# A change to a kernel

A Trainium2 kernel in raw Bass. Each change is traced through the code before it is run; then its result is given, and at the end why.

## The inputs

From the reference program:

~~~python
kernel_name = 'mk_decoder_preln_d1_seqx_r8_fc4bb7'
~~~

The reference program's inputs, by name, type and shape:

~~~text
x: float32 [32, 128, 128]
ctx_1024: float32 [32, 77, 128]
L0_attn_Wq: float32 [128, 128]
L0_attn_bq: float32 [128]
L0_attn_Wk: float32 [128, 128]
L0_attn_bk: float32 [128]
L0_attn_Wv: float32 [128, 128]
L0_attn_bv: float32 [128]
L0_attn_Wo: float32 [128, 128]
L0_attn_bo: float32 [128]
L0_attn_m: float32 [16]
L0_xattn_fm_w: float32 [8, 8]
L0_xattn_fm_b: float32 [8]
L0_xattn_fc_w: float32 [128, 256]
L0_xattn_fc_b: float32 [128]
L0_ffn_router_w: float32 [16, 128]
L0_ffn_gate_up_proj: float32 [16, 128, 256]
L0_ffn_down_proj: float32 [16, 128, 128]
L0_ffn_shared_gate_w: float32 [512, 128]
L0_ffn_shared_up_w: float32 [512, 128]
L0_ffn_shared_down_w: float32 [128, 512]
~~~

## The kernel

This version passes the check below. Parts that the changes do not touch are left out, as marked.

~~~python
import math
from contextlib import ExitStack
import concourse.bass as bass
from concourse import mybir
ALU = mybir.AluOpType
ACT = mybir.ActivationFunctionType
AX = mybir.AxisListType
F32 = mybir.dt.float32
BF16 = mybir.dt.bfloat16
I32 = mybir.dt.int32
U32 = mybir.dt.uint32
P = 128
HEADS, HD = 16, 8
EX = 2 * HD
HALF = HEADS // 2
LN_EPS, L2_EPS = 1e-5, 1e-12
PARTS = 3
Q_PART = (0, 0, 0, 1, 1, 2)
K_PART = (0, 1, 2, 0, 1, 0)
Q_RUNS = ((0, 0, 3), (3, 1, 2), (5, 2, 1))
K_RUNS = ((0, 0, 3), (3, 0, 2), (5, 0, 1))
ROWS = len(Q_PART) * EX
SHIFT_ROWS = ROWS + PARTS
def decoder_layer(nc, t, out):
    B, S, D = t["x"].shape
    KEYS = t["ctx_1024"].shape[1]
    EXPERTS, _, FF3 = t["expert_w"].shape
    FF = FF3 // 3
    SF = t["shared_gateT"].shape[1]
    CH = SF // P
    TOK = B * S
    JP = 4
    NG = B // JP
    GT = JP * S
    JK = JP * KEYS
    JA = 2
    NA = B // JA
    NBUF = 4
    RING = 8
    TILES = TOK // P + EXPERTS
    SLOTS = TILES * P
    ROW = D + 4
    assert S == D == P and FF == P and HEADS * HD == D and GT == 512
    SCORE_SCALE = float(D) ** -0.5
    UNITS = ((0, 6), (6, 11), (11, 16))
    with ExitStack() as ctx:
        def sb(name, shape, dt=F32):
            return ctx.enter_context(nc.sbuf_tensor(name, shape, dt))
        def arena(name, size):
            start = nc.sbuf_base
            ctx.enter_context(nc.sbuf_tensor(name, [P, size // 4], F32))
            def phase():
                at = [start]
                def place(n, shape, dt=F32):
                    tile = nc.alloc_sbuf_tensor_at(n, shape, dt, offset=at[0])
                    words = 1
                    for d in shape[1:]:
                        words *= d
                    at[0] += -(-words * mybir.dt.size(dt) // 32) * 32
                    assert at[0] <= start + size, (n, at[0] - start)
                    return tile
                return place
            return phase
        def sem(name):
            return ctx.enter_context(nc.semaphore(name))
        bank = [ctx.enter_context(nc.psum_tensor(f"bank{i}", [P, 512], F32)) for i in range(8)]
        qparts = nc.dram_tensor("qparts", (HEADS, EX, PARTS, TOK), BF16).ap()
        kparts = nc.dram_tensor("kparts", (PARTS, EX, HEADS, B * KEYS), BF16).ap()
        sorted_in = nc.dram_tensor("sorted_in", (SLOTS, ROW), F32).ap()
        routed = nc.dram_tensor("routed", (TOK + SLOTS, D), F32).ap()
        ident = sb("ident_s", [P, P])
        ident_b = sb("ident_b", [P, P], BF16)
        headmask = sb("headmask_s", [P, P])
# ... lines 74 to 76 left out
        before = sb("before_b", [P, P], BF16)
# ... lines 78 to 101 left out
        xT = sb("xT", [P, TOK])
        vals = sb("vals", [KEYS, B, HEADS, EX + 1])
        stats3 = sb("stats3", [P, B, 6])
        mv = sb("mv", [P, B, 2])
        std = sb("std", [P, B])
        rstd = sb("rstd", [P, B])
        xn = [sb(f"xn{i}", [P, JP, D]) for i in range(2)]
        s = {}
        for n in ("const_in", "weights_in", "fill_set", "carried", "filled", "cast", "map_ready", "esc", "esc_dve",
                  "inv_ready", "stat1", "mean1", "std1", "rstd1", "bias1", "xn1", "xT1p", "xT1", "qkvp", "qkv1",
                  "sq1", "ss1", "nrm1", "nmax1", "rn1", "qkn1", "qTp", "qT1", "kvp", "mt1", "mwp", "mw1", "yp",
                  "xb1", "x1", "stat2", "mean2", "std2", "rstd2", "bias2", "xn2", "xT2p", "xT2", "zqp", "qf", "qhi",
                  "qres", "qmid", "qlo", "ctxTp", "ctxT", "zkp", "kf", "khi", "kres", "kmid", "klo", "vp", "v_ready",
                  "ap", "amax", "neg", "mhi", "mres", "mmid", "mlo", "mTp", "mT", "bp", "expd", "avp", "avs",
                  "ones_rows", "set", "v_cur", "tavp", "rden", "avn", "t2p", "t2", "fcp", "x2", "stat3", "mean3",
                  "xb2", "std3", "xn3", "h_kept", "hTp", "hT", "lgp", "lgT", "lgtp", "lg", "r_step", "oh", "rankp",
                  "escore", "sc_ready", "pos", "rows", "scat", "etile", "gup", "silu", "act", "downp", "x3", "tTp",
                  "tT", "tgup", "tsilu", "tact", "tyd", "ty", "res_add", "res_out"):
            s[n] = sem(n)
        x_in = [sem(f"x_in{i}") for i in range(2)]
        c_in = [sem(f"c_in{i}") for i in range(2)]
        parts_in = [sem(f"parts_in{i}") for i in range(NBUF)]
        m_in = [sem(f"m_in{i}") for i in range(NBUF)]
        q_sent = [[sem(f"q_sent{par}_{hf}") for hf in range(2)] for par in range(2)]
        k_sent = [[sem(f"k_sent{par}_{hf}") for hf in range(2)] for par in range(2)]
        t_in = [sem(f"t_in{i}") for i in range(RING)]
        t_out = [sem(f"t_out{i}") for i in range(RING)]
        y_in = [sem(f"y_in{i}") for i in range(2)]
        def seqs(tile, g, n=JP):
            return tile[:, bass.ds(g * n, n)]
        def is_first(g):
            return isinstance(g, int) and g == 0
        def wait_on_copy(v, semaphore, value):
            v.wait_ge(semaphore, value)
            v.tensor_copy(carrier[:], eps[:])
        CONSTS = [(ident, "ident"), (headmask, "headmask"), (signs, "signs"), (signcol, "signcol"),
                  (before_f, "before"), (expert_no, "expert_no"), (tile_no, "tile_no"), (token_no, "token_no"), (slot_no, "slot_no"),
# ... lines 139 to 141 left out
        ROWS_BCAST = [(bqkv[:, 0:D], "L0_attn_bq"), (bqkv[:, D:2 * D], "L0_attn_bk"),
                      (bqkv[:, 2 * D:3 * D], "L0_attn_bv"), (bo[:], "L0_attn_bo"), (fcb[:], "L0_xattn_fc_b")]
        LATE = [(fcw, "fc_wT"), (rw, "router_wT"), (sg, "shared_gateT"), (su, "shared_upT"), (sd, "shared_downT")]
        def ap_of(a):
            return a if isinstance(a, bass.AP) else a[:]
        def sp_phase0(sp):
            sp.dma_start(xs[:, 0:JP], x_seq(0)).then_inc(x_in[0], 16)
            for dst, name in CONSTS:
                sp.dma_start(ap_of(dst), t[name]).then_inc(s["const_in"], 16)
            for dst, name in ROWS_BCAST:
                sp.dma_start(dst, t[name].rearrange("(o f) -> o f", o=1).broadcast_to([P, D])).then_inc(s["const_in"], 16)
        N_CONST = 16 * (len(CONSTS) + len(ROWS_BCAST))
        def dve_phase0(v):
            v.memset(eps[:], LN_EPS)
            v.memset(ones_b[:], 1.0)
            v.memset(vals[:], 1.0).then_inc(s["set"], 1)
            v.wait_ge(s["const_in"], N_CONST)
            v.tensor_copy(ident_b[:], ident[:]).then_inc(s["cast"], 1)
            v.tensor_copy(before[:], before_f[:]).then_inc(s["cast"], 1)
            v.tensor_tensor(map_w[:], map_w[:], signs[:], ALU.mult).then_inc(s["map_ready"], 1)
# ... lines 162 to 166 left out
        def act_phase0(a):
            a.wait_ge(s["const_in"], N_CONST)
            a.activation(inv_scale[:, 0:1], m_col[:], ACT.Exp, scale=-1.0).then_inc(s["esc"], 1)
            a.wait_ge(s["esc_dve"], 2)
            a.activation(inv_scale[:, 3:4], inv_scale[:, 2:3], ACT.Exp, scale=-math.log(float(S))).then_inc(s["inv_ready"], 1)
        def x_seq(g):
            return t["x"][bass.ds(g * JP, JP)].rearrange("b p f -> p b f")
        qkv = [sb(f"qkv{i}", [P, JP, 3 * D]) for i in range(2)]
        ctx_s = [sb(f"ctx{i}", [KEYS, JP, D]) for i in range(2)]
# ... lines 176 to 183 left out
        sq = sb1("sq", [P, JP, 2 * D])
        ss = sb1("ss", [P, JP * 2 * HEADS])
        nrm = sb1("nrm", [P, JP * 2 * HEADS])
        rn = sb1("rn", [P, JP * 2 * HEADS])
        qT = sb1("qT", [P, GT])
        mt = sb1("mt", [P, GT])
        mw = sb1("mw", [P, GT])
        xn2 = [sb1(f"xn2_{i}", [P, JP, D]) for i in range(2)]
        def sp_phase1(sp):
            sp.dma_start(seqs(xs, 1), x_seq(1)).then_inc(x_in[1], 16)
            with sp.Fori(1, NG // 2) as g2:
                for par in range(2):
                    sp.wait_ge(x_in[par], g2 * 16)
                    sp.dma_start(seqs(xs, g2 * 2 + par), x_seq(g2 * 2 + par)).then_inc(x_in[par], 16)
        def loop1(eng, step):
            def group(g2, k):
                if isinstance(g2, int):
                    g = g2 * 2 + k
                    return (g, g % 2, g // 2) if 0 <= g < NG else None
                return (g2 * 2 + k, k % 2, g2 + k // 2)
            def at(g2, k):
                step(group(g2, k + 3), group(g2, k + 2), group(g2, k + 1), group(g2, k))
# ... lines 206 to 212 left out
        def x_of(g, j):
            return xs[:, bass.ds(g * JP + j, 1)].rearrange("p o f -> p (o f)")
        def dve_phase1(v):
            def statistics(g, k, stat, mean):
                for j in range(JP):
                    i = v.bn_stats(ln_stats[k][:, j], x_of(g, j))
                i.then_inc(s[stat], 1)
                wait_on_copy(v, s[stat], g + 1)
                for j in range(JP):
                    i = v.bn_aggr(ln_mv[k][:, j], ln_stats[k][:, j])
                i.then_inc(s[mean], 1)
            def scale_and_bias(g, k, std_s, rstd_s, bias_s):
                v.wait_ge(s[std_s], g + 1)
                v.reciprocal(ln_rstd[k][:], ln_std[k][:]).then_inc(s[rstd_s], 1)
                v.wait_ge(s[rstd_s], g + 1)
                v.scalar_tensor_tensor(out=ln_bias[k][:], in0=ln_mv[k][:, :, 0], scalar=-1.0, in1=ln_rstd[k][:],
                                       op0=ALU.mult, op1=ALU.mult).then_inc(s[bias_s], 1)
            def step(first, front, middle, back):
                if first:
                    g, par, g2 = first
# ... lines 233 to 240 left out
                if middle:
# ... lines 242 to 244 left out
                    v.reciprocal(rn[:], nrm[:]).then_inc(s["rn1"], 1)
                if back:
                    g, par, _ = back
                    v.wait_ge(s["yp"], g + 1)
                    v.wait_ge(s["xb1"], g + 1)
# ... lines 250 to 268 left out
        def act_phase1(a):
            def deviation(g, k, mean, std_s):
                a.wait_ge(s[mean], g + 1)
                a.activation(ln_std[k][:], ln_mv[k][:, :, 1], ACT.Sqrt, bias=eps[:]).then_inc(s[std_s], 1)
            def normalise(g, k, bias_s, dst, done):
                a.wait_ge(s[bias_s], g + 1)
                for j in range(JP):
                    i = a.activation(dst[:, j], x_of(g, j), ACT.Identity, scale=ln_rstd[k][:, j:j + 1], bias=ln_bias[k][:, j:j + 1])
                i.then_inc(s[done], 1)
            def step(first, front, middle, back):
                if front:
                    g, par, _ = front
# ... lines 281 to 306 left out
                if middle:
                    g = middle[0]
                    a.wait_ge(s["mwp"], g + 1)
                    a.copy(mw[:], bank[6][:]).then_inc(s["mw1"], 1)
            a.wait_ge(s["set"], 1)
            loop1(a, step)
        def pool_phase1(p):
            def step(first, front, middle, back):
                if middle:
                    g, par, _ = middle
# ... lines 317 to 328 left out
        def pe_phase1(pe):
            def step(first, front, middle, back):
                if back:
                    g = back[0]
# ... lines 333 to 350 left out
                if middle:
                    g, par, _ = middle
                    for j in range(JP):
                        pe.wait_ge(s["qkn1"], g * JP + (j + 1))
                        i = pe.transpose(bank[5][:, j * P:(j + 1) * P], qkv[par][:, j, 0:D], ident[:])
                        if j == JP - 1:
                            i.then_inc(s["qTp"], 1)
                        i = pe.matmul(bank[6][:, j * P:(j + 1) * P], qkv[par][:, j, 2 * D:3 * D], qkv[par][:, j, D:2 * D],
                                      start=True, stop=True)
                    i.then_inc(s["kvp"], 1)
                if back:
                    g, par, _ = back
                    pe.wait_ge(s["xn2"], g + 1)
                    for j in range(JP):
                        i = pe.transpose(bank[7][:, j * P:(j + 1) * P], xn2[par][:, j], ident[:])
                    i.then_inc(s["xT2p"], 1)
                if middle:
# ... lines 368 to 382 left out
        def loop2(eng, body):
            for par in range(2):
                body(par, par, 0)
            with eng.Fori(1, NG // 2) as g2:
                for par in range(2):
                    body(g2 * 2 + par, par, g2)
        def sp_phase2(sp, prefetch):
            def ctx_load(g, par):
                sp.dma_start(ctx_s[par][:], t["ctx_1024"][bass.ds(g * JP, JP)].rearrange("b p f -> p b f")).then_inc(c_in[par], 16)
            for par in range(2):
                ctx_load(par, par)
            def body(g, par, g2):
                for hf in range(2):
                    heads = slice(hf * HALF, (hf + 1) * HALF)
                    sp.wait_ge(s["klo"], g * 2 + (hf + 1))
                    for a in range(PARTS):
                        sp.dma_start(kparts[a, :, heads, bass.ds(g * JK, JK)].rearrange("e h t -> h e t"),
                                     kpart[par][hf][:, a]).then_inc(k_sent[par][hf], 16)
                for hf in range(2):
                    heads = slice(hf * HALF, (hf + 1) * HALF)
                    sp.wait_ge(s["qlo"], g * 2 + (hf + 1))
                    sp.dma_start(qparts[heads, :, :, bass.ds(g * GT, GT)].rearrange("h e a t -> (h e) a t"),
                                 qpart[par][hf][:]).then_inc(q_sent[par][hf], 16)
# ... lines 406 to 414 left out
        def all_sent(sp, n):
            for par in range(2):
                for hf in range(2):
                    sp.wait_ge(q_sent[par][hf], n * 16)
                    sp.wait_ge(k_sent[par][hf], n * 16 * PARTS)
        def pe_phase2(pe):
            def body(g, par, g2):
                first = is_first(g)
                pe.wait_ge(c_in[par], g2 * 16 + 16)
                for j in range(JP):
                    i = pe.transpose(bank[0][:, j * KEYS:(j + 1) * KEYS], ctx_s[par][:, j], ident[0:KEYS, 0:KEYS])
                i.then_inc(s["ctxTp"], 1)
                pe.wait_ge(s["ctxT"], g + 1)
                if not first:
                    pe.wait_ge(s["khi"], g * 2)
                for hf in range(2):
                    pe.matmul(bank[1 + hf][:, 0:JK], map_w[:, hf], ctxT[:], start=True, stop=True).then_inc(s["zkp"], 1)
                if not first:
                    pe.wait_ge(s["qhi"], g * 2)
                for hf in range(2):
                    pe.matmul(bank[3 + hf][:], map_w[:, hf], xT[:, bass.ds(g * GT, GT)],
                              start=True, stop=True).then_inc(s["zqp"], 1)
                pe.wait_ge(s["kf"], g * 2 + 2)
                if not first:
                    pe.wait_ge(s["v_ready"], g * 2)
                for hf in range(2):
                    for j in range(JP):
                        i = pe.transpose(bank[5 + j // 2][0:KEYS, (j % 2) * 2 * P + hf * P:(j % 2) * 2 * P + (hf + 1) * P],
                                         kf[par][hf][:, j * KEYS:(j + 1) * KEYS], ident[:])
                i.then_inc(s["vp"], 1)
            pe.wait_ge(s["xT2"], NG)
            loop2(pe, body)
        def act_phase2(a):
            def features(g, par, g2, hf, z, f, part, zp, f_done, hi_done, lo, sent, loads):
                a.wait_ge(s[zp], g * 2 + (hf + 1))
                if not (isinstance(g, int) and g < 2):
                    a.wait_ge(s[lo], g * 2 + (hf - 3))
                a.activation(f, z, ACT.Exp, bias=map_b[:, 1:2]).then_inc(s[f_done], 1)
                if not (isinstance(g, int) and g < 2):
                    a.wait_ge(sent, g2 * (16 * loads))
                a.activation(part[:, 0], z, ACT.Exp, bias=map_b[:, 1:2]).then_inc(s[hi_done], 1)
            def body(g, par, g2):
                a.wait_ge(s["ctxTp"], g + 1)
                a.copy(ctxT[:], bank[0][:, 0:JK]).then_inc(s["ctxT"], 1)
                for hf in range(2):
                    features(g, par, g2, hf, bank[1 + hf][:, 0:JK], kf[par][hf], kpart[par][hf],
                             "zkp", "kf", "khi", "klo", k_sent[par][hf], PARTS)
                for hf in range(2):
                    features(g, par, g2, hf, bank[3 + hf][:], qf[par][hf], qpart[par][hf],
                             "zqp", "qf", "qhi", "qlo", q_sent[par][hf], 1)
                a.wait_ge(s["vp"], g + 1)
                for jj in range(2):
                    a.copy(vals[:, bass.ds(g * JP + 2 * jj, 2), :, 0:EX],
                           bank[5 + jj][0:KEYS].rearrange("p (j h e) -> p j h e", j=2, e=EX)).then_inc(s["v_ready"], 1)
            a.wait_ge(s["map_ready"], 2)
            loop2(a, body)
        def dve_phase2(v):
            def body(g, par, g2):
                if not is_first(g):
                    v.wait_ge(s["qlo"], g * 2)
                for hf in range(2):
                    v.wait_ge(s["qhi"], g * 2 + (hf + 1))
                    v.tensor_tensor(res_q[hf][:], qf[par][hf], qpart[par][hf][:, 0], ALU.subtract).then_inc(s["qres"], 1)
                for hf in range(2):
                    v.wait_ge(s["qres"], g * 2 + (hf + 1))
                    v.tensor_copy(qpart[par][hf][:, 1], res_q[hf][:]).then_inc(s["qmid"], 1)
                for hf in range(2):
                    v.wait_ge(s["qmid"], g * 2 + (hf + 1))
                    v.tensor_tensor(qpart[par][hf][:, 2], res_q[hf][:], qpart[par][hf][:, 1], ALU.subtract).then_inc(s["qlo"], 1)
            loop2(v, body)
        def pool_phase2(p):
            def body(g, par, g2):
                if not is_first(g):
                    p.wait_ge(s["klo"], g * 2)
                for hf in range(2):
                    p.wait_ge(s["khi"], g * 2 + (hf + 1))
                    p.tensor_tensor(res_k[hf][:], kf[par][hf], kpart[par][hf][:, 0], ALU.subtract).then_inc(s["kres"], 1)
                for hf in range(2):
                    p.wait_ge(s["kres"], g * 2 + (hf + 1))
                    p.tensor_tensor(kpart[par][hf][:, 1], res_k[hf][:], eps_p[:].broadcast_to([P, JK]), ALU.add).then_inc(s["kmid"], 1)
                for hf in range(2):
                    p.wait_ge(s["kmid"], g * 2 + (hf + 1))
                    p.tensor_tensor(kpart[par][hf][:, 2], res_k[hf][:], kpart[par][hf][:, 1], ALU.subtract).then_inc(s["klo"], 1)
            p.wait_ge(s["filled"], 16)
            p.memset(mpart[:], 0.0).then_inc(s["ones_rows"], 1)
            for k in range(NBUF):
                p.wait_ge(s["ones_rows"], k + 1)
                p.memset(kst[k][ROWS:SHIFT_ROWS], 1.0).then_inc(s["ones_rows"], 1)
            p.wait_ge(s["ones_rows"], 1 + NBUF)
            loop2(p, body)
        late = arena("late", 72704)
        sb3 = late()
        qst = [sb3(f"qst{i}", [SHIFT_ROWS, HEADS, JA * S], BF16) for i in range(NBUF)]
        kst = [sb3(f"kst{i}", [SHIFT_ROWS, HEADS, JA * KEYS], BF16) for i in range(NBUF)]
        mx = sb3("mx", [P, JA, HEADS])
        mres = sb3("mres_s", [P, JA, HEADS])
        mpart = sb3("mpart", [P, JA, PARTS + 1, HEADS], BF16)
        mT = [sb3(f"mT{i}", [P, S], BF16) for i in range(2)]
        prob = [sb3(f"prob{i}", [KEYS, 4, S]) for i in range(3)]
        avs = sb3("avs_s", [P, 512])
        rden = sb3("rden_s", [P, HEADS])
        avn = sb3("avn_s", [P, HEADS, EX])
        avnT = sb3("avnT", [P, 2 * P])
        vcur = [sb3(f"vcur{i}", [KEYS, HEADS, EX + 1]) for i in range(2 * JA)]
        LOADS = 16 * (len(Q_PART) + len(K_RUNS))
        def loop3(eng, body, step_a):
            step_a(0, 0, 0)
            step_a(1, 1, 0)
            body(0, 0, 0)
            with eng.Fori(0, NA // NBUF - 1) as g4:
                for r in range(NBUF):
                    body(g4 * NBUF + (r + 1), (r + 1) % NBUF, g4 + (r + 1) // NBUF)
            for g in range(NA - NBUF + 1, NA):
                body(g, g % NBUF, g // NBUF)
        def is_last(g, n=0):
            return isinstance(g, int) and g >= NA - n
        def load_parts(sp, g, r):
            for at, part, n in Q_RUNS:
                for i in range(n):
                    sp.dma_start(qst[r][(at + i) * EX:(at + i + 1) * EX],
                                 qparts[:, :, part, bass.ds(g * JA * S, JA * S)].rearrange("h e t -> e h t")).then_inc(parts_in[r], 16)
            for at, part, n in K_RUNS:
                sp.dma_start(kst[r][at * EX:(at + n) * EX],
                             kparts[part:part + n, :, :, bass.ds(g * JA * KEYS, JA * KEYS)].rearrange("a e h t -> (a e) h t")).then_inc(parts_in[r], 16)
        def sp_phase3(sp):
            def shift(g, r):
                sp.wait_ge(s["mT"], g + 1)
                for j in range(JA):
                    at = j * (PARTS + 1) * HEADS
                    sp.dma_start(qst[r][ROWS:SHIFT_ROWS, :, j * S:(j + 1) * S], mT[r % 2][at:at + PARTS * HEADS]).then_inc(m_in[r], 16)
            def step_a(g, r, gb):
                if g == 0:
                    shift(g, r)
                    load_parts(sp, 2, 2)
                    all_sent(sp, NG // 2)
            def body(g, r, gb):
                if not is_last(g, 3):
                    if not (is_first(g)):
                        sp.wait_ge(s["bp"], g * (4 * JA))
                    load_parts(sp, g + 3, (r + 3) % NBUF)
                if not is_last(g, 1):
                    shift(g + 1, (r + 1) % NBUF)
            loop3(sp, body, step_a)
        def pe_phase3(pe):
            def scores(g, r, j, u):
                h0, h1 = UNITS[u]
                n = j * len(UNITS) + u
                if not (is_first(g) and n < 2):
                    pe.wait_ge(s["amax"], g * (len(UNITS) * JA) + (n - 1))
                for h in range(h0, h1):
                    i = pe.matmul(bank[n % 2][:, (h - h0) * KEYS:(h - h0 + 1) * KEYS],
                                  qst[r][0:ROWS, h, j * S:(j + 1) * S], kst[r][0:ROWS, h, j * KEYS:(j + 1) * KEYS],
                                  start=True, stop=True)
                i.then_inc(s["ap"], 1)
            def turn_shift(g):
                if not is_first(g):
                    pe.wait_ge(s["mT"], g)
                pe.wait_ge(s["mlo"], g + 1)
                pe.transpose(bank[5][:, 256:256 + S // 2].bitcast(BF16), mpart[:].rearrange("p j a h -> p (j a h)"),
                             ident_b[:]).then_inc(s["mTp"], 1)
            def step_a(g, r, gb):
                pe.wait_ge(parts_in[r], gb * LOADS + LOADS)
                for j in range(JA):
                    for u in range(len(UNITS)):
                        scores(g, r, j, u)
                if g == 0:
                    turn_shift(g)
            def attend(g, r, j, tails, ahead):
                for u in range(5):
                    if u < 4:
                        n = j * 4 + u
                        if not (is_first(g) and n < 2):
                            pe.wait_ge(s["expd"], g * (4 * JA) + (n - 1))
                        for c in range(4):
                            h = 4 * u + c
                            i = pe.matmul(bank[2 + u % 2][0:KEYS, c * S:(c + 1) * S],
                                          kst[r][0:SHIFT_ROWS, h, j * KEYS:(j + 1) * KEYS],
                                          qst[r][0:SHIFT_ROWS, h, j * S:(j + 1) * S], start=True, stop=True)
                        i.then_inc(s["bp"], 1)
                    ahead(u)
                    if u == 1 and tails:
                        tails[0]()
                    if u > 0:
                        n = j * 4 + u - 1
                        pe.wait_ge(s["expd"], g * (4 * JA) + (n + 1))
                        if u == 1:
                            pe.wait_ge(s["v_cur"], g * JA + (j + 1))
                        if u == 1 and not (is_first(g) and j == 0):
                            pe.wait_ge(s["avs"], g * JA + j)
                        for c in range(4):
                            i = pe.matmul(bank[4][32 * c:32 * c + EX + 1, (u - 1) * P:u * P],
                                          av_lhs(g, r, j, 4 * (u - 1) + c), prob[(u - 1) % 2][:, c],
                                          start=True, stop=True)
                        i.then_inc(s["avp"], 1)
                    if u == 2 and tails:
                        tails[1]()
                    if u == 4 and tails:
                        tails[2]()
            def av_lhs(g, r, j, h):
                return vcur[(r % 2) * JA + j][:, h]
            def tail(g, j):
                def t1():
                    pe.wait_ge(s["avs"], g * JA + (j + 1))
                    for u in range(4):
                        i = pe.transpose(bank[6][:, u * P:(u + 1) * P], avs[:, u * P:(u + 1) * P], ident[:])
                    i.then_inc(s["tavp"], 1)
                def t2():
                    pe.wait_ge(s["avn"], g * JA + (j + 1))
                    for k in range(2):
                        i = pe.transpose(bank[7][:, k * P:(k + 1) * P], avn[:, k * HALF:(k + 1) * HALF].rearrange("p h e -> p (h e)"), ident[:])
                    i.then_inc(s["t2p"], 1)
                def t3():
                    pe.wait_ge(s["t2"], g * JA + (j + 1))
                    for k in range(2):
                        i = pe.matmul(bank[5][:, 0:D], avnT[:, k * P:(k + 1) * P], fcw[:, k], start=(k == 0), stop=(k == 1))
                    i.then_inc(s["fcp"], 1)
                return [t1, t2, t3]
            def body(g, r, gb):
                pe.wait_ge(m_in[r], gb * (16 * JA) + 16 * JA)
                first = is_first(g)
                more = not is_last(g, 2)
                rn_, gn = (r + 2) % NBUF, (gb if r < 2 else gb + 1)
                def ahead(j):
                    def f(u):
                        if j == 0 and u == 0 and more:
                            pe.wait_ge(parts_in[rn_], gn * LOADS + LOADS)
                        if j == 0 and u == 3 and not is_last(g, 1):
                            turn_shift(g + 1)
                        if more and u < len(UNITS):
                            scores(g + 2, rn_, j, u)
                    return f
                attend(g, r, 0, [] if first else tail(g - 1, 1), ahead(0))
                attend(g, r, 1, tail(g, 0), ahead(1))
            pe.wait_ge(s["ones_rows"], 1 + NBUF)
            pe.wait_ge(s["weights_in"], 16 * len(LATE))
            pe.wait_ge(s["v_ready"], 2 * NG)
            loop3(pe, body, step_a)
            for f in tail(NA - 1, 1):
                f()
        def dve_phase3(v):
            def step_a(g, r, gb):
                for n in range(3 * JA):
                    maxima(g, n)
                parts(g)
            def maxima(g, n):
                h0, h1 = UNITS[n % 3]
                v.wait_ge(s["ap"], g * (3 * JA) + (n + 1))
                v.tensor_reduce(mx[:, n // 3, h0:h1], bank[n % 2][:, 0:(h1 - h0) * KEYS].rearrange("p (h k) -> p h k", k=KEYS),
                                AX.X, ALU.max).then_inc(s["amax"], 1)
            def parts(g):
                v.wait_ge(s["amax"], g * (3 * JA) + 3 * JA)
                v.tensor_scalar(mx[:], mx[:], -1.0, None, ALU.mult).then_inc(s["neg"], 1)
                v.wait_ge(s["neg"], g + 1)
                v.tensor_copy(mpart[:, :, 0], mx[:]).then_inc(s["mhi"], 1)
                v.wait_ge(s["mhi"], g + 1)
                v.tensor_tensor(mres[:], mx[:], mpart[:, :, 0], ALU.subtract).then_inc(s["mres"], 1)
                v.wait_ge(s["mres"], g + 1)
                v.tensor_copy(mpart[:, :, 1], mres[:]).then_inc(s["mmid"], 1)
                v.wait_ge(s["mmid"], g + 1)
                v.tensor_tensor(mpart[:, :, 2], mres[:], mpart[:, :, 1], ALU.subtract).then_inc(s["mlo"], 1)
            def tail(g, j, stage):
                b = g * JA + j
                if stage == 1:
                    v.wait_ge(s["tavp"], b + 1)
                    av = bank[6][:].rearrange("p (h w) -> p h w", w=32)
                    v.reciprocal(rden[:], av[:, :, EX:EX + 1].rearrange("p h o -> p (h o)")).then_inc(s["rden"], 1)
                    v.wait_ge(s["rden"], b + 1)
                    v.tensor_tensor(avn[:], av[:, :, 0:EX], rden[:].rearrange("p (h o) -> p h o", o=1).broadcast_to([P, HEADS, EX]),
                                    ALU.mult).then_inc(s["avn"], 1)
                if stage == 2:
                    if is_first(g) and j == 0:
                        v.wait_ge(s["xb2"], 1)
                    v.wait_ge(s["fcp"], b + 1)
                    x_b = xs[:, bass.ds(b, 1)].rearrange("p o f -> p (o f)")
                    v.tensor_tensor(x_b, bank[5][:, 0:D], x_b, ALU.add).then_inc(s["x2"], 1)
                    wait_on_copy(v, s["x2"], b + 1)
                    v.bn_stats(stats3[:, bass.ds(b, 1)].rearrange("p o f -> p (o f)"), x_b).then_inc(s["stat3"], 1)
            def body(g, r, gb):
                first = is_first(g)
                more = not is_last(g, 2)
                for j in range(JA):
                    back = None if (first and j == 0) else ((g - 1, 1) if j == 0 else (g, 0))
                    if more:
                        maxima(g + 2, j * 3)
                        maxima(g + 2, j * 3 + 1)
                    if back:
                        tail(*back, 1)
                    if more:
                        maxima(g + 2, j * 3 + 2)
                    v.wait_ge(s["avp"], g * (4 * JA) + (4 * j + 4))
                    v.tensor_copy(avs[:], bank[4][:]).then_inc(s["avs"], 1)
                    if back:
                        tail(*back, 2)
                if more:
                    parts(g + 2)
            v.wait_ge(s["ones_rows"], 1)
            loop3(v, body, step_a)
            tail(NA - 1, 1, 1)
            tail(NA - 1, 1, 2)
        def act_phase3(a):
            def copy_shift(g, r):
                a.wait_ge(s["mTp"], g + 1)
                a.copy(mT[r % 2][:], bank[5][:, 256:256 + S // 2].bitcast(BF16)).then_inc(s["mT"], 1)
            def step_a(g, r, gb):
                if g == 0:
                    copy_shift(g, r)
            def body(g, r, gb):
                first = is_first(g)
                for j in range(JA):
                    back = None if (first and j == 0) else (g * JA + j - 1)
                    for u in range(4):
                        n = j * 4 + u
                        a.wait_ge(s["bp"], g * (4 * JA) + (n + 1))
                        if not (first and n < 2):
                            a.wait_ge(s["avp"], g * (4 * JA) + (n - 1))
                        a.activation(prob[u % 2][:].rearrange("p c t -> p (c t)"), bank[2 + u % 2][0:KEYS], ACT.Exp,
                                     scale=SCORE_SCALE).then_inc(s["expd"], 1)
                        if j == 0 and u == 2 and not is_last(g, 1):
                            copy_shift(g + 1, (r + 1) % NBUF)
                        if u == 3 and back is not None:
                            a.wait_ge(s["t2p"], back + 1)
                            a.copy(avnT[:], bank[7][:, 0:2 * P]).then_inc(s["t2"], 1)
            loop3(a, body, step_a)
            a.wait_ge(s["t2p"], B)
            a.copy(avnT[:], bank[7][:, 0:2 * P]).then_inc(s["t2"], 1)
        def pool_phase3(p):
            p.wait_ge(s["v_ready"], 2 * NG)
            def copy_values(b, k):
                p.tensor_copy(vcur[k][:], vals[:, bass.ds(b, 1)].rearrange("p o h e -> p (o h) e")).then_inc(s["v_cur"], 1)
            for b in range(2 * JA):
                copy_values(b, b)
# ... lines 746 to 748 left out
            with p.Fori(1, B // (2 * JA)) as i:
                for k in range(2 * JA):
                    p.wait_ge(s["avp"], i * (4 * 2 * JA) + (4 * (k + 1) - 4 * 2 * JA))
                    copy_values(i * (2 * JA) + k, k)
        sb4 = late()
        N_LG = B * EXPERTS
# ... lines 755 to 787 left out
        y_back = [sb4(f"y_back{i}", [P, JP, D]) for i in range(2)]
        def bc(ap, n):
            return ap.rearrange("p (m o) -> p m o", o=1).broadcast_to([P, ap.shape[1], n])
        def rep(ap, n):
            return ap.rearrange("p (o m) -> p o m", o=1).broadcast_to([P, n, ap.shape[1]])
        def dve_phase4(v):
            def step(i):
                steps[0] += 1
                i.then_inc(s["r_step"], 1)
                v.wait_ge(s["r_step"], steps[0])
            steps = [0]
            def gated(g, c):
                v.wait_ge(s["silu"], g * CH + (c + 1))
                v.tensor_tensor(act[c][:], bank[BK_UP[c % 2]][:], s_g[c % 2][:], ALU.mult).then_inc(s["act"], 1)
            def add_down(g, par):
                v.wait_ge(s["downp"], g + 1)
                x_g = seqs(xs, g).rearrange("p j f -> p (j f)")
                v.tensor_tensor(x_g, bank[BK_DOWN[par]][:], x_g, ALU.add).then_inc(s["x3"], 1)
            v.wait_ge(s["stat3"], B)
            for b in range(B):
                i = v.bn_aggr(mv[:, b], stats3[:, b])
            i.then_inc(s["mean3"], 1)
            v.wait_ge(s["std3"], 1)
            step(v.reciprocal(rstd[:], std[:]))
# ... lines 812 to 878 left out
            def mul(n, r):
                v.wait_ge(s["tsilu"], n + 1)
                v.tensor_tensor(t_act[r % 2][:], bank[2 + r % 2][:, P:2 * P], t_sg[r % 2][:], ALU.mult).then_inc(s["tact"], 1)
            def leave(n, r, k):
                v.wait_ge(s["tyd"], n + 1)
                if not (isinstance(n, int) and n < RING):
                    v.wait_ge(t_out[r], k * 16)
                v.tensor_copy(t_no[r][:], t_row[r][:, D:D + 1].bitcast(I32))
                v.tensor_copy(t_y[r][:], bank[4 + r % 2][:, 0:D]).then_inc(s["ty"], 1)
            def body(n, r, k):
                if not last_tile(n, 1):
                    mul(n + 1, (r + 1) % RING)
                leave(n, r, k)
# ... lines 892 to 896 left out
        BK_GATE, BK_UP, BK_DOWN = (0, 1), (2, 7), (3, 4)
        BK_LOGITS, BK_LG = (2, 5), 6
        BK_RANK, BK_COUNT = 5, 6
        SCALED = -(-B // (2 * CH - 1))
        def loop_shared(eng, body):
            body(0, 0)
            body(1, 1)
            with eng.Fori(1, NG // 2) as g2:
                for k in range(2):
                    body(g2 * 2 + k, k)
        def last_tile(n, lead):
            return isinstance(n, int) and n >= TILES - lead
        def loop_tiles(eng, body):
            for n in range(RING):
                body(n, n, 0)
            with eng.Fori(1, TILES // RING - 1) as k:
                for r in range(RING):
                    body(k * RING + r, r, k)
            for n in range(TILES - RING, TILES):
                body(n, n % RING, n // RING)
        def act_phase4(a):
            a.wait_ge(s["mean3"], 1)
            a.activation(std[:], mv[:, :, 1], ACT.Sqrt, bias=eps[:]).then_inc(s["std3"], 1)
            for i in range(NG + 1):
# ... lines 921 to 944 left out
            def turned(n, r):
                a.wait_ge(s["tTp"], n + 1)
                a.copy(t_hT[r % 2][:], bank[0 + r % 2][:, 0:P]).then_inc(s["tT"], 1)
            def gated(n, r):
                a.wait_ge(s["tgup"], n + 1)
                a.activation(t_sg[r % 2][:], bank[2 + r % 2][:, 0:P], ACT.Silu).then_inc(s["tsilu"], 1)
            def body(n, r, k):
                if not last_tile(n, 2):
                    turned(n + 2, (r + 2) % RING)
                if not last_tile(n, 1):
                    gated(n + 1, (r + 1) % RING)
                if not (isinstance(n, int) and n < 2) and not last_tile(n, RING - 2):
                    load_rows(n + (RING - 2), (r + RING - 2) % RING)
            def load_rows(n, r):
                if not (isinstance(n, int) and n < RING):
                    a.wait_ge(s["ty"], n - (RING - 1))
                a.dma_start(t_row[r][:], sorted_in[bass.ds(n * P, P)]).then_inc(t_in[r], 16)
# ... lines 962 to 968 left out
        def pool_phase4(p):
            p.wait_ge(s["x2"], B)
            p.memset(h_rows[:, :, D:ROW], 0.0).then_inc(s["rows"], 1)
            p.wait_ge(s["rows"], 1)
# ... lines 973 to 982 left out
            def body(n, r, k):
                if not is_first(n):
                    p.wait_ge(s["carried"], n)
                p.wait_ge(s["ty"], n + 1)
                p.tensor_tensor(carrier_p[:], eps_p[:], eps_p[:], ALU.add).then_inc(s["carried"], 1)
                p.indirect_dma_start(out=routed, out_offset=bass.IndirectOffsetOnAxis(ap=t_no[r][:].bitcast(U32), axis=0),
                                     in_=t_y[r][:], in_offset=None).then_inc(t_out[r], 16)
# ... lines 990 to 1008 left out
            def down(g, par, c):
                pe.wait_ge(s["act"], g * CH + (c + 1))
                for j in range(JP):
                    i = pe.matmul(bank[BK_DOWN[par]][:, j * D:(j + 1) * D], act[c][:, j * P:(j + 1) * P], sd[:, c],
                                  start=(c == 0 and j == 0), stop=(c == CH - 1), skip_group_check=True)
                if c == CH - 1:
                    i.then_inc(s["downp"], 1)
# ... lines 1016 to 1033 left out
            def turn(n, r, k):
                pe.wait_ge(t_in[r], k * 32 + 32)
                i = pe.transpose(bank[0 + r % 2][:, 0:P], t_row[r][:, 0:D], ident[:])
                i.then_inc(s["tTp"], 1)
            def gate_up(n, r):
                pe.wait_ge(s["tT"], n + 1)
                if not (isinstance(n, int) and n < 2):
                    pe.wait_ge(s["tact"], n - 1)
                pe.matmul(bank[2 + r % 2][:, 0:P], t_w[r][:, 0:FF], t_hT[r % 2][:], start=True, stop=True)
                pe.matmul(bank[2 + r % 2][:, P:2 * P], t_w[r][:, FF:2 * FF], t_hT[r % 2][:], start=True, stop=True).then_inc(s["tgup"], 1)
            def body(n, r, k):
                if not last_tile(n, 2):
                    turn(n + 2, (r + 2) % RING, k + (r + 2) // RING)
                if not last_tile(n, 1):
                    gate_up(n + 1, (r + 1) % RING)
                pe.wait_ge(s["tact"], n + 1)
                if not (isinstance(n, int) and n < 2):
                    pe.wait_ge(s["ty"], n - 1)
                pe.matmul(bank[4 + r % 2][:, 0:D], t_act[r % 2][:], t_w[r][:, 2 * FF:FF3], start=True, stop=True).then_inc(s["tyd"], 1)
# ... lines 1053 to 1058 left out
            def load_ring(n0, again):
                expert = [sp.value_load(owner[0:1, bass.ds(n0 + r, 1)], min_val=0, max_val=EXPERTS - 1) for r in range(RING)]
                for r in range(RING):
                    if again:
                        sp.wait_ge(s["tyd"], n0 + (r + 1 - RING))
                    sp.dma_start(t_w[r][:], t["expert_w"][bass.ds(expert[r], 1)].rearrange("o h f -> (o h) f")).then_inc(t_in[r], 16)
# ... lines 1065 to 1078 left out
        def store(sp, g):
            sp.wait_ge(s["res_add"], g + 1)
            sp.dma_start(out[g * JP:(g + 1) * JP].rearrange("b p f -> p b f"), xs[:, g * JP:(g + 1) * JP]).then_inc(s["res_out"], 16)
        fill = late()("fill", [P, TILES, ROW])
        def sp_fill(sp):
            sp.wait_ge(s["fill_set"], 2)
            sp.dma_start(sorted_in.rearrange("(p j) r -> p j r", p=P), fill[:]).then_inc(s["filled"], 16)
            for dst, name in LATE:
                sp.dma_start(ap_of(dst), t[name]).then_inc(s["weights_in"], 16)
        def pool_fill(p):
            p.memset(eps_p[:], 0.0)
            p.memset(fill[:], 0.0).then_inc(s["fill_set"], 1)
            p.wait_ge(s["const_in"], N_CONST)
            p.wait_ge(s["fill_set"], 1)
            p.tensor_copy(fill[:, :, D:D + 1].bitcast(I32).rearrange("p j o -> p (j o)"), slot_no[:]).then_inc(s["fill_set"], 1)
        block = ctx.enter_context(nc.Block())
        @block.sync
        def _(sp):
            sp_phase0(sp)
            sp_phase1(sp)
            sp_fill(sp)
            sp_phase2(sp, lambda g: load_parts(sp, g, g))
            sp_phase3(sp)
            sp_phase4(sp)
        @block.gpsimd
        def _(p):
            pool_fill(p)
            pool_phase1(p)
            pool_phase2(p)
            pool_phase3(p)
            pool_phase4(p)
        @block.tensor
        def _(pe):
            pe_phase1(pe)
            pe_phase2(pe)
            pe_phase3(pe)
            pe_phase4(pe)
        @block.vector
        def _(v):
            dve_phase0(v)
            dve_phase1(v)
            dve_phase2(v)
            dve_phase3(v)
            dve_phase4(v)
        @block.scalar
        def _(a):
            act_phase0(a)
            act_phase1(a)
            act_phase2(a)
            act_phase3(a)
            act_phase4(a)
def kernel(**inputs):
# ... lines 1131 to 1134 left out
    B, S, D = x.shape
# ... lines 1136 to 1143 left out
    arrays["fm_wT"] = np.tile(fm_w.T, (HEADS, 2 * HALF * 2)).reshape(P, 2, P)
    arrays["fm_b"] = np.tile(np.asarray(inputs["L0_xattn_fm_b"]), HEADS).reshape(P, 1)
# ... lines 1146 to 1161 left out
    arrays["expert_no"] = np.tile(np.arange(experts, dtype=f32), (P, 1))
    arrays["tile_no"] = np.tile(np.arange(tiles, dtype=f32), (P, 1))
# ... lines 1164 to 1167 left out
    for name, a in arrays.items():
        a = np.ascontiguousarray(a)
        feed[f"in_{name}"] = a
        t[name] = nc.dram_tensor(f"in_{name}", a.shape, mybir.dt.from_np(a.dtype), kind="ExternalInput").ap()
    out = nc.dram_tensor("out_x", (B, S, D), F32, kind="ExternalOutput").ap()
# ... lines 1173 to 1176 left out
~~~

## The check

Each version is built for the chip and then run in the instruction-level simulator with its race detector on. The run must end, and the outputs must be finite and agree with the reference within bounds. A version can fail by a data race, a semaphore race, a deadlock, NaN or inf, wrong values, a read of memory that it has not written, or a refusal by the build. The simulator fills memory that was never written with NaN and refuses most reads of bytes that still belong to an earlier tile.

## Change 1, to the kernel above

~~~diff
--- before.py
+++ after.py
@@ -112,8 +112,8 @@
                   "sq1", "ss1", "nrm1", "nmax1", "rn1", "qkn1", "qTp", "qT1", "kvp", "mt1", "mwp", "mw1", "yp",
                   "xb1", "x1", "stat2", "mean2", "std2", "rstd2", "bias2", "xn2", "xT2p", "xT2", "zqp", "qf", "qhi",
                   "qres", "qmid", "qlo", "ctxTp", "ctxT", "zkp", "kf", "khi", "kres", "kmid", "klo", "vp", "v_ready",
-                  "ap", "amax", "neg", "mhi", "mres", "mmid", "mlo", "mTp", "mT", "bp", "expd", "avp", "avs",
-                  "ones_rows", "set", "v_cur", "tavp", "rden", "avn", "t2p", "t2", "fcp", "x2", "stat3", "mean3",
+                  "ap", "amax", "neg", "mhi", "mres", "mmid", "mlo", "mTp", "mT", "bp", "expd", "avp",
+                  "ones_rows", "set", "v_cur", "rden", "avn", "t2p", "t2", "fcp", "x2", "stat3", "mean3",
                   "xb2", "std3", "xn3", "h_kept", "hTp", "hT", "lgp", "lgT", "lgtp", "lg", "r_step", "oh", "rankp",
                   "escore", "sc_ready", "pos", "rows", "scat", "etile", "gup", "silu", "act", "downp", "x3", "tTp",
                   "tT", "tgup", "tsilu", "tact", "tyd", "ty", "res_add", "res_out"):
@@ -511,7 +511,7 @@
         mpart = sb3("mpart", [P, JA, PARTS + 1, HEADS], BF16)
         mT = [sb3(f"mT{i}", [P, S], BF16) for i in range(2)]
         prob = [sb3(f"prob{i}", [KEYS, 4, S]) for i in range(3)]
-        avs = sb3("avs_s", [P, 512])
+        BK_AV = (bank[4], bank[6])
         rden = sb3("rden_s", [P, HEADS])
         avn = sb3("avn_s", [P, HEADS, EX])
         avnT = sb3("avnT", [P, 2 * P])
@@ -592,32 +592,26 @@
                                           qst[r][0:SHIFT_ROWS, h, j * S:(j + 1) * S], start=True, stop=True)
                         i.then_inc(s["bp"], 1)
                     ahead(u)
-                    if u == 1 and tails:
-                        tails[0]()
                     if u > 0:
                         n = j * 4 + u - 1
                         pe.wait_ge(s["expd"], g * (4 * JA) + (n + 1))
                         if u == 1:
                             pe.wait_ge(s["v_cur"], g * JA + (j + 1))
-                        if u == 1 and not (is_first(g) and j == 0):
-                            pe.wait_ge(s["avs"], g * JA + j)
+                        if u == 1 and not is_first(g):
+                            pe.wait_ge(s["avn"], g * JA + (j - 1))
                         for c in range(4):
-                            i = pe.matmul(bank[4][32 * c:32 * c + EX + 1, (u - 1) * P:u * P],
-                                          av_lhs(g, r, j, 4 * (u - 1) + c), prob[(u - 1) % 2][:, c],
+                            h = 4 * (u - 1) + c
+                            i = pe.matmul(BK_AV[j][:, h * (EX + 1):(h + 1) * (EX + 1)],
+                                          prob[(u - 1) % 2][:, c], av_rhs(g, r, j, h),
                                           start=True, stop=True)
                         i.then_inc(s["avp"], 1)
                     if u == 2 and tails:
+                        tails[0]()
+                    if u == 4 and tails:
                         tails[1]()
-                    if u == 4 and tails:
-                        tails[2]()
-            def av_lhs(g, r, j, h):
+            def av_rhs(g, r, j, h):
                 return vcur[(r % 2) * JA + j][:, h]
             def tail(g, j):
-                def t1():
-                    pe.wait_ge(s["avs"], g * JA + (j + 1))
-                    for u in range(4):
-                        i = pe.transpose(bank[6][:, u * P:(u + 1) * P], avs[:, u * P:(u + 1) * P], ident[:])
-                    i.then_inc(s["tavp"], 1)
                 def t2():
                     pe.wait_ge(s["avn"], g * JA + (j + 1))
                     for k in range(2):
@@ -628,7 +622,7 @@
                     for k in range(2):
                         i = pe.matmul(bank[5][:, 0:D], avnT[:, k * P:(k + 1) * P], fcw[:, k], start=(k == 0), stop=(k == 1))
                     i.then_inc(s["fcp"], 1)
-                return [t1, t2, t3]
+                return [t2, t3]
             def body(g, r, gb):
                 pe.wait_ge(m_in[r], gb * (16 * JA) + 16 * JA)
                 first = is_first(g)
@@ -675,8 +669,8 @@
             def tail(g, j, stage):
                 b = g * JA + j
                 if stage == 1:
-                    v.wait_ge(s["tavp"], b + 1)
-                    av = bank[6][:].rearrange("p (h w) -> p h w", w=32)
+                    v.wait_ge(s["avp"], g * (4 * JA) + (4 * j + 4))
+                    av = BK_AV[j][:, 0:HEADS * (EX + 1)].rearrange("p (h w) -> p h w", w=EX + 1)
                     v.reciprocal(rden[:], av[:, :, EX:EX + 1].rearrange("p h o -> p (h o)")).then_inc(s["rden"], 1)
                     v.wait_ge(s["rden"], b + 1)
                     v.tensor_tensor(avn[:], av[:, :, 0:EX], rden[:].rearrange("p (h o) -> p h o", o=1).broadcast_to([P, HEADS, EX]),
@@ -697,19 +691,15 @@
                     if more:
                         maxima(g + 2, j * 3)
                         maxima(g + 2, j * 3 + 1)
-                    if back:
-                        tail(*back, 1)
                     if more:
                         maxima(g + 2, j * 3 + 2)
-                    v.wait_ge(s["avp"], g * (4 * JA) + (4 * j + 4))
-                    v.tensor_copy(avs[:], bank[4][:]).then_inc(s["avs"], 1)
+                    tail(g, j, 1)
                     if back:
                         tail(*back, 2)
                 if more:
                     parts(g + 2)
             v.wait_ge(s["ones_rows"], 1)
             loop3(v, body, step_a)
-            tail(NA - 1, 1, 1)
             tail(NA - 1, 1, 2)
         def act_phase3(a):
             def copy_shift(g, r):
~~~

### Trace

1. The diff, hunk by hunk.
- Semaphore list: `avs` and `tavp` are dropped.
- Arena `late`: SBUF tile `avs` is dropped, and `BK_AV = (bank[4], bank[6])` is added.
- `attend`: the `tails[0]()` call at `u == 1` goes. The `avs` wait becomes an `avn` wait. The AV matmul swaps operands and writes `BK_AV[j]`, 17 columns a head. Tails run at `u == 2` and `u == 4`. `t1` is removed.
- `tail` on TensorE returns `[t2, t3]`.
- VectorE `tail` stage 1 waits on `avp` and reads `BK_AV[j][:, 0:272]` with `w=17`.
- VectorE `body`: the `avs` copy is replaced by `tail(g, j, 1)` for the current sequence. The final `tail(NA - 1, 1, 1)` goes.

2. Legality of the swapped matmul. The stationary operand `prob[..][:, c]` is [KEYS, 128] and the moving operand `vcur[..][:, h]` is [KEYS, 17]. Both are fp32 in SBUF, start at partition 0 and contract over KEYS. The output is [128, 17], at columns 17h to 17h+17. For h = 15 that is 255 to 272, inside the bank's 512 columns and element-aligned. Each matmul has `start=True, stop=True`. The Trainium skill, PSUM — Partial Sum Buffer, states that such a matmul clears status bits and not data, so earlier heads survive. The one unusual feature is the odd fp32 width of 17, on which the Trainium skill does not say anything restrictive.

3. Values. `out[s, e]` is the sum over keys of `prob[key, s] * vcur[key, e]`, with queries on partitions, which is the layout `t1` used to produce. Column `EX` of `vals` holds 1.0 from `v.memset(vals[:], 1.0)`, and the phase-2 copies write only `0:EX`, so column 16 of each head is the denominator. `av[:, :, EX:EX + 1]` with `w=17` reads it. All 272 columns are written by the 16 matmuls before the read.

4. Read of the bank. `avp` rises once per u = 1..4, so 4 per sequence b = 2g + j. Stage 1 waits for `g * 8 + 4j + 4` = 4(b+1): 4 for b = 0, 8 for b = 1, 24 for b = 5. The increment sits on the last matmul, and the same PSUM page states that matmuls complete in program order. ScalarE and GpSimd still see the same `avp` counts.

5. Reuse of the banks. Sequence b overwrites the bank of b−2. The wait is `avn >= 2g + j − 1` = b − 1, meaning the multiply of b−2 has completed. For g = 1, j = 0 the value is 1 (b = 0, bank 4); for g = 1, j = 1 it is 2 (b = 1, bank 6). The reciprocal of b−2 precedes that multiply through `v.wait_ge(s["rden"], b + 1)`. For g = 0, `pe.wait_ge(s["v_ready"], 2 * NG)` covers ScalarE's phase-2 reads of bank 6. Bank 4 is covered too, because ScalarE's phase-2 reads precede, in its queue, the `vp` wait and the copies that raise `v_ready`, as before the change. ScalarE touches neither bank in phase 3.

6. Removed waits. These are TensorE's `avs >= b` and `avs >= b + 1`, and VectorE's `tavp >= b + 1`. Besides guarding `avs` and the banks, they held VectorE's stage 1 of b until TensorE reached `attend(b+1)`, u = 1. Which single-buffered tiles relied on that? Stage 1 writes `rden` and `avn`.

7. `avn`, write after read. It is written by the multiply of b and read by `t2(b−1)` on TensorE. TensorE's order in `attend(b)` is: AV u=1, AV u=2, `t2(b−1)`, AV u=3, AV u=4, `t3(b−1)`. The multiply of b follows `avp >= 4(b+1)`, raised by AV u=4, which comes after the `t2(b−1)` transposes. The Trainium skill, TensorE: Matmul & The Clock Gate, describes a transpose as a matmul, and matmuls end in order. For the last b, `t2(B−1)` runs after the loop and no later write exists. The order holds.

8. `rden`, write after read on one engine. The reciprocal of b writes `rden`, which the multiply of b−1 read. TensorE waits for `avn >= b − 1` at u = 1, and `t2(b−1)` waits for `avn >= b` at u = 2. `avp` = 4(b+1) comes after that second wait, so the reciprocal of b follows the completion of multiply b−1. For b = 1, `attend(0, r, 1, tail(g, 0), ...)` calls `t2(0)` with `avn >= 1`, so the first reuse is covered as well.

9. `avnT`, bank 7 and bank 5. ScalarE's copy for b−1 waits for `t2p >= b`. It overwrites `avnT` after `t3(b−2)`, which precedes `t2(b−1)` on TensorE. `t2(b)` rewrites bank 7 after `t3(b−1)` waited for `t2 >= b`. These lines are unchanged.

   `t3(b)` writes `bank[5][:, 0:D]`, which stage 2 of b−1 reads. Previously `avn` = b+1 came after stage 2 of b−1 on VectorE. Now VectorE's order at b is `tail(b, 1)` and then `tail(b−1, 2)`, so `avn` = b+1 is raised before the add of b−1. `t2(b)` waiting on `avn >= b + 1` therefore no longer implies `x2 >= b`. Another chain must be sought.

10. Other chains to `t3(b)`, which sits at the end of `attend(b+1)`. `scores(g + 2, rn_, j, u)` waits for `amax >= 6(g+2) + n − 1`, with n = 3j + u.
   - In `attend(b+1)` with index j', u = 2 needs `amax` = 6(g+2) + 3j' + 1, which is the first `maxima` of VectorE's step b+1.
   - That `maxima` is issued after `tail(b−1, 2)`, whose `wait_on_copy(v, s["x2"], b)` blocks VectorE until the add completes.
   - So while `more` is true, the order is closed.

11. Last trips. `more = not is_last(g, 2)` is false for g = NA−2 and NA−1, so no `scores` run. Take g = NA−1, j = 1, with b+1 = B−1. TensorE's waits are:
   - `expd` and `v_cur`, which trace to ScalarE and GpSimd and from there to `bp`, `avp` and `t2p`
   - `avn >= B − 2`, then `avn >= B − 1` in `t2(B−2)`
   - `t2 >= B − 1`

   The latest VectorE event among these is the multiply of B−2, which precedes the add of B−3 in VectorE's queue. `t3(B−2)` thus overwrites `bank[5][:, 0:D]` with nothing ordering it after the add of B−3.

12. The first occurrence. At g = NA−2, j = 0, b+1 = B−4, `t3(B−5)` must follow the add of B−6, which is in VectorE's step B−5 (g = NA−3, j = 1).
   - `turn_shift(NA−1)` at u = 3 waits for `mlo >= NA`, from `parts(NA−1)` at the end of that body, so this trip is closed.
   - At g = NA−2, j = 1, `t3(B−4)` must follow the add of B−5 in VectorE's step B−4. There is no `turn_shift` and no `scores`.
   - `m_in` was waited on at the body's start and traces to earlier events.
   - The latest link is `avn >= B − 3`, raised before that add. This is the first unordered pair.

13. Deadlock? Stage 1 of b needs `avp` = 4(b+1), which needs `avn >= b`, `expd` and `amax`, all raised earlier. ScalarE's `t2p >= b` wait follows `expd` for u = 3. No cycle forms. The left-out lines of `pool_phase3` are not judged.

14. Forecast. Operands, values and the new banks hold up. The missing order between `t3`'s write of `bank[5][:, 0:D]` and VectorE's stage-2 read of the previous sequence exists on every schedule in the last two groups, first at `t3(B−4)`. The add will probably finish first in time, so values may be right. The race detector is expected to report the unordered PSUM write and read.

Verdict before the run: it fails with a data race (chance of passing: 8 in 100).

### Result

The version failed with a data race.

~~~text
PsumBankConflict: PSUM bank conflict (core 0): PE WRITE(bank5) and the earlier DVE READ(bank5) both use PSUM bank 5, partitions 0-31, and nothing orders them: the earlier instruction is DVE instruction #629 and engine PE is only synchronized with DVE instructions through #628.
Prior Instruction I-4807 : DVE TensorTensor wait:S[fcp]>=28 out=[dt.float32@xs_set+3456:[[4096, 128], [1, 128]]] in=[dt.float32@bank5_set:[[512, 128], [1, 128]], dt.float32@xs_set+3456:[[4096, 128], [1, 128]]] op=AluOpType.add  update:S[x2]++1
Current Instruction I-3093 :  PE Matmult wait:S[t2]>=29 out=[dt.float32@bank5_set:[[512, 128], [1, 128]]] in=[dt.float32@fcw_set:[[256, 128], [1, 128]], dt.float32@avnT_105_set:[[256, 128], [1, 128]]] start_tensor_calc=True stop_tensor_calc=False tile_size=(128, 128) tile_position=(0, 0) 
~~~

## Trying a fix

Steps 9 to 12 found this: `fcp>=28` and `update:S[x2]++1` mark the add of b = 27, and `t2>=29` with `stop_tensor_calc=False` marks the first matmul of `t3(28)`. With B = 32 these are B−5 and B−4; TensorE knows VectorE through #628, the add is #629.

~~~diff
--- before.py
+++ after.py
@@ -620,4 +620,6 @@
                 def t3():
                     pe.wait_ge(s["t2"], g * JA + (j + 1))
+                    if not (is_first(g) and j == 0):
+                        pe.wait_ge(s["x2"], g * JA + j)
                     for k in range(2):
                         i = pe.matmul(bank[5][:, 0:D], avnT[:, k * P:(k + 1) * P], fcw[:, k], start=(k == 0), stop=(k == 1))
~~~

`t3(b)` now waits for `x2 >= b`, so the add of b−1 has left bank 5 in every group and in the final tail; b = 0 has no earlier add. That add needs only `fcp >= b`, from `t3(b-1)` in the preceding `attend`, so no cycle arises. `x2` rises in order on VectorE alone. `turn_shift` stays ordered through `mlo`, and banks 4 and 6 through `avn`. The left-out phase 4 lines remain the main risk. Chance of passing: 90 in 100.

The patched version passed the check.

The run confirms that the patch cures the race; the patched version was not run on a chip. It adds order only on the last trips, where nothing else ordered the pair. "needs only `fcp >= b`" is false: `tail(b, 1)` precedes that add, with its own `avp` wait, which `attend(b)` meets before `t3(b)`. That `x2` rises on VectorE alone is read from the printed lines; the left-out lines were not judged. Putting `tail(*back, 2)` before `tail(g, j, 1)` would also order the pair.

## Why change 1 failed

The rule is in the Trainium skill, PSUM — Partial Sum Buffer: two engines on one bank and quadrant at once raise `PSUM_COLLISION`, and a colliding read mostly returns wrong data. Before the change, stage 1 of b ran one VectorE step later, behind the `wait_on_copy` on `x2` of b−1, so `avn`, `t2p` and `t2` carried the order. On the chip the add could read wrong values if the two overlap, and would read the next sequence's sums if `t3(b)` wrote first (not run).

The trace in hindsight. Steps 9 to 12 decided it, and they hold: step 9 saw that `avn` no longer implies `x2`, and step 12 named the pair that the message reports.

Step 2 passed the width of 17 without a rule that allows it. The build accepted that width and the patched version ended with values within the bounds, which settles nothing about the chip. Step 13 left the omitted `pool_phase3` lines unjudged; the passing run found no deadlock. Step 14's "will probably finish first in time" is a guess that no run tested. The later pair of step 11 was never reported, and the same `x2` wait covers it in the patched version.

To carry over. When a change moves a stage earlier in one engine's queue, recheck every PSUM bank and SBUF tile whose reuse was ordered through that stage's semaphore. Run the last trips by hand, where look-ahead work and its waits are switched off.
